# A change to a kernel

A Trainium2 kernel in raw Bass. Each change is traced through the code before it is run; then its result is given, and at the end why.

## The kernel

This version passes the check below. Parts that the changes do not touch are left out, as marked.

~~~python
from contextlib import ExitStack
import numpy as np
import concourse.bass as bass
from concourse import mybir
F32 = mybir.dt.float32
F32R = mybir.dt.float32r
# ... lines 7 to 12 stand in the diff
P = 128
NB = 4
S = 512
D = 512
C = 128
T = NB * S
TT = S // P
NT = T // P
KD = D // P
F = 256
E = 7
CAP = T // E
GE = -(-CAP // P)
GSZ = [min(P, CAP - g * P) for g in range(GE)]
# ... lines 27 to 36 stand in the diff
    with ExitStack() as stack:
        def alloc(where, name, shape, dt=F32):
            return where.enter_context(nc.sbuf_tensor(name, shape, dt))
        def sb(name, shape, dt=F32):
            return alloc(stack, name, shape, dt)
        def pair(where, name, shape):
            return [alloc(where, f"{name}_{part}", shape, F32R) for part in ("hi", "lo")]
        def sem(name):
            return stack.enter_context(nc.semaphore(name))
# ... lines 46 to 53 stand in the diff
        gt = sb("gt", [P, 2])
        eb = sb("eb", [P, E])
        w1_raw = sb("w1_raw", [P, KD, 2 * F])
        w2_raw = sb("w2_raw", [P, 2, D])
        w1s = pair(stack, "w1s", [P, KD, 2 * F])
        w2s = pair(stack, "w2s", [P, 2, D])
        w1r = [pair(stack, "w1r0", [P, KD, 2 * F])]
        w2r = [pair(stack, "w2r0", [P, 2, D])]
        xs = sb("xs", [P, NT, D])
        hT = pair(stack, "hT", [P, KD, S])
        th = sb("th", [P, 2, S])
# ... lines 65 to 115 stand in the diff
        mvx = sb("mvx", [P, TT, 2])
        vq = sb("vq", [P, TT])
        vs = sb("vs", [P, TT])
        rs = sb("rs", [P, TT])
# ... lines 120 to 122 left out
        coef = sb("coef", [P, TT])
        bnh = sb("bnh", [P, TT, 6])
        mvh = sb("mvh", [P, TT, 2])
# ... lines 126 to 137 stand in the diff
            kvc = alloc(early, "kvc", [P, TT, C])
            xT = alloc(early, "xT", [P, TT, S])
            outT = alloc(early, "outT", [P, S])
            Wk_rows = alloc(early, "Wk_rows", [P, C])
            gw_raw = alloc(early, "gw_raw", [P, KD, P])
            gw = pair(early, "gw", [P, KD, P])
            zT = alloc(early, "zT", [P, S])
        with ExitStack() as late:
            w1r.append(pair(late, "w1r1", [P, KD, 2 * F]))
            w2r.append(pair(late, "w2r1", [P, 2, D]))
            xg = [alloc(late, f"xg{i}", [P, GE, D]) for i in range(2)]
            yr = [alloc(late, f"yr{i}", [P, GE, D]) for i in range(2)]
# ... lines 150 to 156 stand in the diff
            ("ld_wk", "ld_rows", "ld_ctx", "ld_xb", "ld_w1", "ld_w2"))
        ld_x = [sem(f"ld_x{i}") for i in range(NB)]
        st_h = sem("st_h")
        st_out = sem("st_out")
        gath = [sem(f"gath{i}") for i in range(2)]
        scat = [sem(f"scat{i}") for i in range(2)]
        y_landed = sem("y_landed")
        c_pool, c_iota, c_wk, c_wkT, c_tanh, c_gw = (sem(n) for n in ("c_pool", "c_iota", "c_wk", "c_wkT", "c_tanh", "c_gw"))
        w1_hi, w1_lo, w2_hi, w2_lo = (sem(n) for n in ("w1_hi", "w1_lo", "w2_hi", "w2_lo"))
        p_ctxT, p_xT, p_kvT, p_kvc, p_outT, p_S = (sem(n) for n in
            ("p_ctxT", "p_xT", "p_kvT", "p_kvc", "p_outT", "p_S"))
        e_ctxT, e_xT, e_kvT, e_kvcT, e_kvc, e_outT = (sem(n) for n in
            ("e_ctxT", "e_xT", "e_kvT", "e_kvcT", "e_kvc", "e_outT"))
        e_ssq, e_vs, e_rs, e_scaled, e_logit, e_exp, e_vh, e_rh, e_h = (sem(n) for n in
            ("e_ssq", "e_vs", "e_rs", "e_scaled", "e_logit", "e_exp", "e_vh", "e_rh", "e_h"))
# ... lines 172 to 179 stand in the diff
        def bc(ap, shape):
# ... lines 181 to 190 stand in the diff
        @block.sync
        def _(sp):
            def row(v, n):
# ... lines 194 to 214 left out
            with sp.Fori(0, NB - 1) as b:
                sp.wait_ge(p_ctxT, b + 1)
                sp.dma_start(ctxb[:, :, :], ctx_rows[bass.ds(b + 1, 1), :, :, :].rearrange("o p t c -> (o p) t c")).then_inc(ld_ctx, 16)
                sp.wait_ge(p_xT, TT * b + TT)
                sp.dma_start(xb[:, :, :], x_rows[bass.ds(b + 1, 1), :, :, :].rearrange("o p t d -> (o p) t d")).then_inc(ld_xb, 16)
                sp.wait_ge(e_h, b + 1)
                sp.dma_start(h_rows[bass.ds(b, 1), :, :, :].rearrange("o p t d -> (o p) t d"), h[:, :, :]).then_inc(st_h, 16)
# ... lines 222 to 226 left out
            sp.dma_start(h_rows[NB - 1], h[:, :, :]).then_inc(st_h, 16)
            with sp.Fori(0, NB) as b:
                sp.wait_ge(e_y, TT * b + 2 * TT)
                sp.dma_start(out_rows[bass.ds(b, 1), :, :, :].rearrange("o p t d -> (o p) t d"),
                             xs[:, bass.ds(b * TT, TT), :]).then_inc(st_out, 16)
            w1_rows = rw1.rearrange("e (k p) f -> e p k f", p=P)
            w2_rows = rw2.rearrange("e (k p) d -> e p k d", p=P)
            with sp.Fori(1, E) as e:
                sp.wait_ge(w1_lo, W1N * e + W1N)
                sp.dma_start(w1_raw[:, :, :], w1_rows[bass.ds(e, 1), :, :, :].rearrange("o p k f -> (o p) k f")).then_inc(ld_w1, 16)
                sp.wait_ge(w2_lo, W2N * e + W2N)
                sp.dma_start(w2_raw[:, :, :], w2_rows[bass.ds(e, 1), :, :, :].rearrange("o p k d -> (o p) k d")).then_inc(ld_w2, 16)
        @block.tensor
        def _(pe):
            def transpose(out_ap, in_ap, n=P):
                return nc.tensor.transpose(out_ap, in_ap, ident[0:n, 0:n])
            def product(out_ap, pieces):
                todo = [(w[i], m[j]) for w, m in pieces for i, j in ((0, 0), (0, 1), (1, 0))]
                for n, (w, m) in enumerate(todo):
                    last = nc.tensor.matmul(out_ap, w, m, start=n == 0, stop=n == len(todo) - 1)
# ... lines 247 to 250 left out
            def context(b):
# ... lines 252 to 254 left out
                for t in range(TT):
                    last = transpose(bank[0][:, t * P:(t + 1) * P], ctxb[:, t, :])
                last.then_inc(p_ctxT, 1)
            def x_cols(b, j, bk):
                for t in range(TT):
                    last = transpose(bank[bk][:, t * P:(t + 1) * P], xb[:, t, j * P:(j + 1) * P])
                last.then_inc(p_xT, 1)
            def keys(b):
                later = not isinstance(b, int) or b > 0
# ... lines 264 to 276 left out
            def keys_back(b):
                pe.wait_ge(e_kvcT, b + 1)
                pe.wait_ge(e_xT, TT * b + 1)
                for t in range(TT):
                    last = transpose(bank[1][:, t * C:(t + 1) * C], kvcT[:, t * P:(t + 1) * P])
                last.then_inc(p_kvc, 1)
                x_cols(b, 3, 2)
            def attend(b):
                pe.wait_ge(e_kvc, b + 1)
                for j in range(TT):
                    if j != 1:
                        pe.wait_ge(e_xT, TT * b + max(j, 1) + 1)
                    last = nc.tensor.matmul(bank[3][:, :], kvc[:, j, :], xT[:, j, :], start=j == 0, stop=j == TT - 1)
                last.then_inc(p_outT, 1)
            def scores(b):
# ... lines 292 to 294 left out
            def rows_back(f):
                later = not isinstance(f, int) or f > 0
                pe.wait_ge(e_h, f + 1)
                for k in range(KD):
# ... lines 299 to 306 left out
                    for t in range(TT):
                        last = transpose(bank[HT_BANK[k]][:, t * P:(t + 1) * P], h[:, t, k * P:(k + 1) * P])
                    last.then_inc(p_hT, 1)
                pe.wait_ge(e_hT, KD * f + KD)
                pe.wait_ge(e_z, f + 1)
                product(bank[7][:, :], [(both(gw, A, k, A), both(hT, A, k, A)) for k in range(KD)]).then_inc(p_zT, 1)
            def logits(f):
                pe.wait_ge(e_zT, f + 1)
                for t in range(TT):
                    last = transpose(zps[:, t, :], zT[:, t * P:(t + 1) * P])
                last.then_inc(p_z, 1)
            def up(f):
                for half in range(2):
                    pe.wait_ge(e_y, TT * f + 3 + half)
                    for w_col, bk, done in ((F, X2_BANK[half], p_x2), (0, X1_BANK[half], p_x1)):
# ... lines 322 to 324 left out
                        product(bank[bk][:, :], [(both(w1s, A, k, col), both(hT, A, k, A)) for k in range(KD)]).then_inc(done, 1)
            def down(f, t):
                pe.wait_ge(e_glo, 2 * f + 2)
                if t == 3:
                    pe.wait_ge(e_y, TT * f + TT + 1)
                col = slice(t * P, (t + 1) * P)
                product(bank[Y_BANK[t]][:, :], [(both(gT, A, k, col), both(w2s, A, k, A)) for k in range(2)]).then_inc(p_y, 1)
            pe.wait_ge(c_pool, 4)
# ... lines 333 to 336 left out
            for b in range(2):
# ... lines 338 to 343 left out
                if b == 0:
                    scores(0)
# ... lines 346 to 348 left out
            scores(1)
            rows_back(0)
            logits(0)
            with pe.Fori(2, NB) as b:
# ... lines 353 to 356 left out
                down(b - 2, 0)
                logits(b - 1)
                more_x(b)
                down(b - 2, 1)
                keys_back(b)
                down(b - 2, 2)
                attend(b)
                down(b - 2, 3)
                scores(b)
            up(NB - 2)
            rows_back(NB - 1)
            down(NB - 2, 0)
            logits(NB - 1)
# ... lines 370 to 395 stand in the diff
                    if not isinstance(e, int) or e > 0:
                        pe.wait_ge(f_hgT, KD * e - KD + k + 1)
                    for g in range(GE):
                        last = transpose(bank[k][:, g * P:g * P + GSZ[g]], xg[par][0:GSZ[g], g, k * P:(k + 1) * P], GSZ[g])
                    last.then_inc(q_hgT, 1)
            def routed_up(e, par):
                pe.wait_ge(f_hgT, KD * e + KD)
                pe.wait_ge(w1_lo, W1N * e + 2 * W1N)
                for half in range(2):
                    for part, (w_col, done) in enumerate(((F, q_x2), (0, q_x1))):
                        bk = 2 * half + part
                        if not isinstance(e, int) or e > 0:
                            pe.wait_ge(f_y, GE * e - GE + bk + 1) if bk < GE else pe.wait_ge(f_g, 2 * e)
                        col = slice(w_col + half * P, w_col + half * P + P)
                        product(bank[4 + bk][:, 0:CAP], [(both(w1r[par], A, k, col), both(hgT, A, k, A)) for k in range(KD)]).then_inc(done, 1)
            def routed_down(e, par):
                pe.wait_ge(f_glo, 2 * e + 2)
                pe.wait_ge(w2_lo, W2N * e + 2 * W2N)
                for g in range(GE):
                    col = slice(g * P, g * P + GSZ[g])
                    product(bank[4 + g][0:GSZ[g], :], [(both(gT, A, k, col), both(w2r[par], A, k, A)) for k in range(2)]).then_inc(q_y, 1)
# ... lines 417 to 419 left out
            with pe.Fori(1, E, 2) as e:
# ... lines 421 to 428 left out
        def _(act):
            def copy(dst, src):
                return nc.scalar.activation(dst, src, ACT.Copy)
# ... lines 432 to 478 left out
            def gate_tanh(f, half):
                act.wait_ge(p_x2, 2 * f + half + 1)
                nc.scalar.activation(th[:, half, :], bank[X2_BANK[half]][:, :], ACT.Tanh, scale=0.5).then_inc(e_th, 1)
            def gate_upper(f, half):
                act.wait_ge(e_g, 2 * f + half + 1)
                copy(gT[0][:, half, :], gf[:, half, :]).then_inc(e_ghi, 1)
# ... lines 485 to 488 left out
            nc.scalar.activation(gt[:, :], gates[:, :], ACT.Tanh).then_inc(c_tanh, 1)
# ... lines 490 to 496 left out
            with act.Fori(2, NB) as b:
# ... lines 498 to 506 left out
            exps(NB - 1)
            gate_upper(NB - 2, 0)
            gate_tanh(NB - 2, 1)
# ... lines 510 to 521 stand in the diff
                    act.wait_ge(q_hgT, KD * e + k + 1)
                    copy(hgT[0][:, k, :], bank[k][:, 0:CAP]).then_inc(f_hi, 1)
            def routed_tanh(e, half):
                act.wait_ge(q_x2, 2 * e + half + 1)
                nc.scalar.activation(th[:, half, 0:CAP], bank[4 + 2 * half][:, 0:CAP], ACT.Tanh, scale=0.5).then_inc(f_th, 1)
            def routed_gate_upper(e, half):
                act.wait_ge(f_g, 2 * e + half + 1)
                copy(gT[0][:, half, 0:CAP], gf[:, half, 0:CAP]).then_inc(f_ghi, 1)
            def scaled(e, par, g):
# ... lines 531 to 537 stand in the diff
                w1, w2 = w1r[1 - par], w2r[1 - par]
                gathered_upper(e)
                for g in range(GE):
                    if not last:
# ... lines 542 to 545 left out
                if not last:
# ... lines 547 to 549 left out
                if not last:
# ... lines 551 to 553 left out
            act.wait_ge(r_idx, 1)
            expert(0, 0)
            with act.Fori(1, E - 2, 2) as e:
# ... lines 557 to 560 left out
            for g in range(GE):
                scaled(E - 1, 0, g)
        @block.gpsimd
        def _(pool):
# ... lines 565 to 582 stand in the diff
                g_.tensor_tensor(rs[:, :], vs[:, :], mhalf[:, :], ALU.pow).then_inc(e_rs, 1)
            def inverse_root_rows(b):
                pool.wait_ge(e_vh, b + 1)
                g_.tensor_tensor(rh[:, :], vh[:, :], mhalf[:, :], ALU.pow).then_inc(e_rh, 1)
            def lower_weights(n, w1, w2):
                for w, raw, pieces, hi, lo in ((w1, w1_raw, W1N, w1_hi, w1_lo), (w2, w2_raw, W2N, w2_hi, w2_lo)):
                    for k in range(pieces):
                        pool.wait_ge(hi, pieces * n + k + 1)
                        g_.tensor_tensor(w[1][:, k, :], raw[:, k, :], w[0][:, k, :].bitcast(F32), ALU.subtract).then_inc(lo, 1)
            inverse_root_scores(0)
            lower_weights(0, w1s, w2s)
            inverse_root_rows(0)
# ... lines 595 to 605 stand in the diff
                                          bounds_check=T - 1).then_inc(gath[e % 2], 16)
            rows = out.rearrange("b s d -> (b s) d")
            g_.sem_inc(y_landed, 2)
# ... lines 609 to 611 left out
            for e in range(E):
# ... lines 613 to 615 left out
                if e >= 1:
                    pool.wait_ge(scat[(e - 1) % 2], 16 * GE * ((e - 1) // 2 + 1))
                    g_.sem_inc(y_landed, 1)
                pool.wait_ge(f_y, GE * (e + 1))
                for g in range(GE):
                    g_.indirect_dma_start(rows, index(e, g), yr[e % 2][0:GSZ[g], g, :], None, bounds_check=T - 1,
                                          compute_op=ALU.add).then_inc(scat[e % 2], 16)
            for i in range(2):
                pool.wait_ge(scat[i], 16 * GE * len(range(i, E, 2)))
        @block.vector
        def _(dve):
            v = nc.vector
            def settle():
                return v.drain()
            v.sem_inc(e_y, TT)
            v.sem_inc(e_z, 1)
            def tile_of(t):
                return xs[:, t, :] if isinstance(t, int) else xs[:, bass.ds(t, 1), :].rearrange("p o d -> p (o d)")
            def x_stats(b):
# ... lines 635 to 640 left out
                v.tensor_scalar(vq[:, :], mvx[:, :, 1], EPS_LN, EPS_SIM * SIM_SCALE2, ALU.add, ALU.mult)
            def centre_keys(b):
# ... lines 643 to 645 left out
                v.tensor_scalar(kvcT[:, :], kvT[:, :], kvsum[:, 0:1], None, ALU.subtract).then_inc(e_kvcT, 1)
            def score_variance(b):
                dve.wait_ge(e_ssq, TT * b + TT)
                v.scalar_tensor_tensor(vs[:, :], ssq[:, :], 1.0 / S, vq[:, :], ALU.mult, ALU.add).then_inc(e_vs, 1)
            def softmax_inputs(b):
                dve.wait_ge(e_rs, b + 1)
                for t in range(TT):
                    v.scalar_tensor_tensor(prob[:, t, :], bank[t][:, :], rs[:, t:t + 1], gamma_b[:, :],
                                           ALU.mult, ALU.mult).then_inc(e_scaled, 1)
# ... lines 655 to 669 left out
            def row_stats(b):
# ... lines 671 to 676 left out
                v.tensor_scalar(vh[:, :], mvh[:, :, 1], EPS_LN, None, ALU.add).then_inc(e_vh, 1)
            def normalise(b):
                dve.wait_ge(e_rh, b + 1)
                if not isinstance(b, int) or b > 0:
                    dve.wait_ge(p_hT, KD * b)
                    dve.wait_ge(st_h, 16 * b)
                for t in range(TT):
                    last = v.tensor_scalar(h[:, t, :], tile_of(b * TT + t), mvh[:, t, 0:1], rh[:, t:t + 1],
                                           ALU.subtract, ALU.mult)
                last.then_inc(e_h, 1)
            def rows_lower(f):
                for k in range(KD):
                    dve.wait_ge(e_hi, KD * f + k + 1)
                    v.tensor_tensor(hT[1][:, k, :], bank[HT_BANK[k]][:, :], hT[0][:, k, :].bitcast(F32), ALU.subtract).then_inc(e_hT, 1)
            def take_logits(f):
                dve.wait_ge(p_z, f + 1)
                zt = z[:, :, f * TT:(f + 1) * TT] if isinstance(f, int) else z[:, :, bass.ds(f * TT, TT)]
                v.tensor_tensor(zt.rearrange("p e t -> p t e"), zps[:, :, 0:E], bc(eb[:, :].unsqueeze(1), [P, TT, E]), ALU.add).then_inc(e_z, 1)
            def gate(f, half):
                dve.wait_ge(e_th, 2 * f + half + 1)
                v.scalar_tensor_tensor(th[:, half, :], th[:, half, :], 1.0, bank[X2_BANK[half]][:, :], ALU.add, ALU.mult).then_inc(e_u, 1)
                settle()
                dve.wait_ge(p_x1, 2 * f + half + 1)
                v.scalar_tensor_tensor(gf[:, half, :], th[:, half, :], 0.5, bank[X1_BANK[half]][:, :], ALU.mult, ALU.mult).then_inc(e_g, 1)
            def gate_lower(f, half):
                dve.wait_ge(e_ghi, 2 * f + half + 1)
                v.tensor_tensor(gT[1][:, half, :], gf[:, half, :], gT[0][:, half, :].bitcast(F32), ALU.subtract).then_inc(e_glo, 1)
            def add_shared(f, t):
                dve.wait_ge(p_y, TT * f + t + 1)
                v.scalar_tensor_tensor(tile_of(f * TT + t), bank[Y_BANK[t]][:, :], gt[:, 1:2], tile_of(f * TT + t),
                                       ALU.mult, ALU.add).then_inc(e_y, 1)
# ... lines 708 to 727 stand in the diff
            softmax_inputs(0)
            dve.wait_ge(c_gw, 2)
            v.tensor_tensor(gw[1][:, :, :], gw_raw[:, :, :], gw[0][:, :, :].bitcast(F32), ALU.subtract).then_inc(c_gw, 1)
# ... lines 731 to 740 left out
            with dve.Fori(2, NB) as b:
# ... lines 742 to 751 left out
                add_shared(b - 2, 0)
                centre_keys(b)
                take_logits(b - 1)
                add_shared(b - 2, 1)
                add_shared(b - 2, 2)
                add_shared(b - 2, 3)
# ... lines 758 to 765 left out
            gate_lower(NB - 2, 1)
            rows_lower(NB - 1)
            add_shared(NB - 2, 0)
# ... lines 769 to 900 stand in the diff
                    v.tensor_tensor(hgT[1][:, k, :], bank[k][:, 0:CAP], hgT[0][:, k, :].bitcast(F32), ALU.subtract).then_inc(f_hgT, 1)
            def lower_w1(n, w1, k):
                dve.wait_ge(w1_hi, W1N * n + k + 1)
                v.tensor_tensor(w1[1][:, k, :], w1_raw[:, k, :], w1[0][:, k, :].bitcast(F32), ALU.subtract).then_inc(w1_lo, 1)
            def lower_w2(n, w2, k):
                dve.wait_ge(w2_hi, W2N * n + k + 1)
                v.tensor_tensor(w2[1][:, k, :], w2_raw[:, k, :], w2[0][:, k, :].bitcast(F32), ALU.subtract).then_inc(w2_lo, 1)
            def routed_gate(e, half):
                dve.wait_ge(f_th, 2 * e + half + 1)
                v.scalar_tensor_tensor(th[:, half, 0:CAP], th[:, half, 0:CAP], 1.0, bank[4 + 2 * half][:, 0:CAP],
                                       ALU.add, ALU.mult)
                settle()
                dve.wait_ge(q_x1, 2 * e + half + 1)
                v.scalar_tensor_tensor(gf[:, half, 0:CAP], th[:, half, 0:CAP], 0.5, bank[5 + 2 * half][:, 0:CAP],
                                       ALU.mult, ALU.mult).then_inc(f_g, 1)
            def routed_gate_lower(e, half):
                dve.wait_ge(f_ghi, 2 * e + half + 1)
                v.tensor_tensor(gT[1][:, half, 0:CAP], gf[:, half, 0:CAP], gT[0][:, half, 0:CAP].bitcast(F32),
                                ALU.subtract).then_inc(f_glo, 1)
            def expert(e, par):
                last = isinstance(e, int) and e == E - 1
                gathered_lower(e)
                if not last:
# ... lines 924 to 926 left out
                if not last:
# ... lines 928 to 930 left out
                if not last:
                    lower_w2(e + 2, w2r[1 - par], 0)
                routed_gate_lower(e, 1)
                if not last:
# ... lines 935 to 958 left out
~~~

## The check

Each version is built for the chip and then run in the instruction-level simulator with its race detector on. The run must end, and the outputs must be finite and agree with the reference within bounds. A version can fail by a data race, a semaphore race, a deadlock, NaN or inf, wrong values, a read of memory that it has not written, or a refusal by the build. The simulator fills memory that was never written with NaN and refuses most reads of bytes that still belong to an earlier tile.

## Change 1, to the kernel above

~~~diff
--- before.py
+++ after.py
@@ -7,6 +7,7 @@
 BF16 = mybir.dt.bfloat16
 I32 = mybir.dt.int32
 U32 = mybir.dt.uint32
+U8 = mybir.dt.uint8
 ALU = mybir.AluOpType
 ACT = mybir.ActivationFunctionType
 AX = mybir.AxisListType
@@ -27,10 +28,10 @@
 SIM_SCALE2 = 512.0
 EPS_SIM = 1e-6
 EPS_LN = 1e-5
-UNMASKED = -1e30
-DIGIT = 4
-ROUNDS = 32 // DIGIT
-CAND = 2 ** DIGIT - 1
+LEVELS = 4
+NIBBLE = 16
+CAND = NIBBLE - 1
+ROUNDS = 2 * LEVELS
 W1N, W2N = KD, 2
 NV = 5
 def build(nc, x, ctx_in, g_x, g_f, W_k, b_k, gamma, beta, gate_w, ebias, sw1, sw2, rw1, rw2, out):
@@ -46,8 +47,9 @@
         bank = [stack.enter_context(nc.psum_tensor(f"bank{i}", [P, 512], F32)) for i in range(8)]
         h_dram = nc.dram_tensor("h_rows", [T, D], F32, kind="Internal").ap()
         ident = sb("ident", [P, P])
-        lower = sb("lower", [P, P], BF16)
+        later = sb("later", [P, P], BF16)
         ones = sb("ones", [P, P], BF16)
+        minus = sb("minus", [P, P], BF16)
         WkT = sb("WkT", [P, C])
         bk_col = sb("bk_col", [P, 1])
         gates = sb("gates", [P, 2])
@@ -65,51 +67,52 @@
         gf = sb("gf", [P, 2, S])
         gT = pair(stack, "gT", [P, 2, S])
         z = sb("z", [P, E, NT])
-        zs = sb("zs", [P, E, NT])
         z2 = sb("z2", [P, E, NT])
         m1 = sb("m1", [P, NT])
         eq = sb("eq", [P, E, NT])
         key = sb("key", [P, E, NT])
-        one1 = sb("one1", [P, E, NT])
-        one2 = sb("one2", [P, E, NT])
+        one = sb("one", [P, 2, E, NT])
         mask = sb("mask", [P, E, NT])
         pref = sb("pref", [P, E, 1])
         prefi = sb("prefi", [P, E, 1], I32)
+        signs = sb("signs", [P, E, NT], I32)
+        ordered = sb("ordered", [P, E, NT], I32)
+        plane = sb("plane", [P, LEVELS, E, NT], BF16)
         wt = sb("wt", [P, E, NT])
-        thr = sb("thr", [P, E], I32)
-        digit = sb("digit", [P, CAND + 1], I32)
-        digs = sb("digs", [P, ROUNDS, CAND + 1], I32)
-        steps = sb("steps", [P, ROUNDS, CAND], I32)
-        cand = sb("cand", [P, E, CAND], I32)
-        fold = sb("fold", [P, E, CAND], I32)
-        candf = sb("candf", [P, E, CAND], I32)
-        reach = sb("reach", [P, E, CAND], I32)
-        dbits = sb("dbits", [P, E], I32)
-        above = sb("above", [P, E, NT], BF16)
-        tie = sb("tie", [P, E, NT], BF16)
-        kept = sb("kept", [P, E, NT], BF16)
-        tot = sb("tot", [P, E, NT])
-        cum = sb("cum", [P, E, NT])
-        rank = sb("rank", [P, E, NT])
+        wpart = sb("wpart", [P, E, NT], BF16)
+        high = sb("high", [P, CAND, NT], BF16)
+        low = sb("low", [P, CAND, NT], BF16)
+        rest = sb("rest", [P, E, NT], BF16)
+        above_by = sb("above_by", [P, E, NT], BF16)
+        reach = sb("reach", [P, E, CAND])
+        digit = sb("digit", [P, E])
+        flags = sb("flags", [P, 2, E, NT], BF16)
+        cum = sb("cum", [P, 2, E, NT])
+        rank = sb("rank", [P, 2, E, NT])
         room = sb("room", [P, E])
-        nofirst = sb("nofirst", [P, E, NT])
+        nofirst = sb("nofirst", [P, 2, E, NT])
+        fits = sb("fits", [P, E, NT])
+        before = sb("before", [P, E, NT])
+        kept = sb("kept", [P, E, NT])
         slot = sb("slot", [P, E, NT], I32)
-        slo = sb("slo", [P, E, NT], BF16)
         slf = sb("slf", [P, E, NT], I32)
-        slg = sb("slg", [P, E, NT])
+        slg = sb("slg", [P, E, NT], I32)
+        slgf = sb("slgf", [P, E, NT], BF16)
+        group = sb("group", [P, GE, E * NT], BF16)
+        row1 = sb("row1", [P, E, NT])
+        rowc = sb("rowc", [P, 2, E, NT])
+        srow = sb("srow", [P, 2, NT], BF16)
         iota_s = sb("iota_s", [P, P, NT], BF16)
         row_i = sb("row_i", [P, 1], I32)
         row_f = sb("row_f", [P, 1])
         tile_i = sb("tile_i", [P, NT], I32)
         tile_f = sb("tile_f", [P, NT])
-        vals = sb("vals", [P, E, NT, NV])
-        ing = sb("ing", [P, E, NT])
-        wrest = sb("wrest", [P, E, NT])
-        wpart = sb("wpart", [P, E, NT], BF16)
-        slots = sb("slots", [P, E, GE, NV])
-        tokf = sb("tokf", [P, E * GE])
-        tok = sb("tok", [P, E * GE], I32)
-        wslot = sb("wslot", [P, E * GE])
+        told = sb("told", [P, 2 * NV, E * NT], BF16)
+        ing = sb("ing", [P, GE, E * NT], BF16)
+        slots = sb("slots", [P, NV, GE * E])
+        tok = sb("tok", [P, GE * E], I32)
+        wsum = sb("wsum", [P, GE * E])
+        wslot = sb("wslot", [P, GE * E])
         kvsum = sb("kvsum", [P, 1])
         ssq = sb("ssq", [P, TT])
         bnx = sb("bnx", [P, TT, 6])
@@ -126,12 +129,12 @@
         vh = sb("vh", [P, TT])
         rh = sb("rh", [P, TT])
         with ExitStack() as early:
-            h = alloc(early, "h", [P, TT, D])
             xb = alloc(early, "xb", [P, TT, D])
             prob = alloc(early, "prob", [P, TT, S])
             ctxb = alloc(early, "ctxb", [P, TT, C])
             gamma_b = alloc(early, "gamma_b", [P, S])
             beta_b = alloc(early, "beta_b", [P, S])
+            h = alloc(early, "h", [P, TT, D])
             ctxT = alloc(early, "ctxT", [P, S])
             kvT = alloc(early, "kvT", [P, S])
             kvcT = alloc(early, "kvcT", [P, S])
@@ -150,7 +153,7 @@
             hgT = pair(late, "hgT", [P, KD, CAP])
         with ExitStack() as between:
             hot = alloc(between, "hot", [P, 2, P, NT], BF16)
-            place = alloc(between, "place", [P, E, NT, GE * NV], BF16)
+            place = alloc(between, "place", [P, 2 * NV, GE, E * NT], BF16)
             hit = alloc(between, "hit", [P, E, CAND, NT], BF16)
         block = stack.enter_context(nc.Block())
         ld_wk, ld_rows, ld_ctx, ld_xb, ld_w1, ld_w2 = (sem(n) for n in
@@ -172,8 +175,8 @@
         p_hT, p_zT, p_z, p_x2, p_x1, p_y = (sem(n) for n in ("p_hT", "p_zT", "p_z", "p_x2", "p_x1", "p_y"))
         e_hi, e_hT, e_zT, e_z, e_th, e_u, e_g, e_ghi, e_glo, e_y = (sem(n) for n in
             ("e_hi", "e_hT", "e_zT", "e_z", "e_th", "e_u", "e_g", "e_ghi", "e_glo", "e_y"))
-        r_sig, r_hit, r_cnt, r_tie, r_tieP, r_kept, r_keptP, r_hot, r_slot, r_idx = (sem(n) for n in
-            ("r_sig", "r_hit", "r_cnt", "r_tie", "r_tieP", "r_kept", "r_keptP", "r_hot", "r_slot", "r_idx"))
+        r_sig, r_one, r_told, r_hit, r_cnt, r_flags, r_flagsP, r_hot, r_slot, r_idx = (sem(n) for n in
+            ("r_sig", "r_one", "r_told", "r_hit", "r_cnt", "r_flags", "r_flagsP", "r_hot", "r_slot", "r_idx"))
         q_hgT, q_x2, q_x1, q_y = (sem(n) for n in ("q_hgT", "q_x2", "q_x1", "q_y"))
         f_hi, f_hgT, f_th, f_g, f_ghi, f_glo, f_y = (sem(n) for n in
             ("f_hi", "f_hgT", "f_th", "f_g", "f_ghi", "f_glo", "f_y"))
@@ -181,10 +184,9 @@
             return ap.broadcast_to(shape)
         counts = bank[7][:, 0:E * CAND]
         zps = bank[7][:, :].rearrange("p (t e) -> p t e", e=P)
-        prefix_ps = bank[7][:, 128:128 + E * NT]
-        total_ps = bank[7][:, 256:256 + E * NT]
-        slots_ps = bank[7][:, 384:384 + E * GE * NV]
-        above_ps = bank[0][:, 0:E * NT]
+        total_ps = bank[7][:, 0:2 * E * NT]
+        prefix_ps = bank[7][:, 2 * E * NT:4 * E * NT]
+        slots_ps = bank[0][:, 0:NV * GE * E]
         HT_BANK = (4, 6, 5, 4)
         X2_BANK, X1_BANK = (5, 6), (4, 5)
         Y_BANK = (6, 4, 5, 6)
@@ -370,26 +372,27 @@
             for t in range(1, TT):
                 down(NB - 2, t)
             up(NB - 1)
-            for t in range(TT):
-                down(NB - 1, t)
-            with pe.Fori(0, ROUNDS) as r:
-                pe.wait_ge(r_hit, r + 1)
+            def count(r):
+                for half in range(2):
+                    pe.wait_ge(r_hit, 2 * r + half + 1)
+                    for t in range(half * NT // 2, (half + 1) * NT // 2):
+                        last = nc.tensor.matmul(counts, ones[:, :], hit[:, :, :, t], start=t == 0, stop=t == NT - 1)
+                last.then_inc(r_cnt, 1)
+            for r in range(ROUNDS):
+                count(r)
+                if r < TT:
+                    down(NB - 1, r)
+            pe.wait_ge(r_flags, 1)
+            both_flags = flags[:, :, :, :].rearrange("p a e t -> p (a e t)")
+            nc.tensor.matmul(total_ps, ones[:, :], both_flags, start=True, stop=True)
+            nc.tensor.matmul(prefix_ps, later[:, :], both_flags, start=True, stop=True).then_inc(r_flagsP, 1)
+            for c in range(2):
+                pe.wait_ge(r_hot, c + 1)
                 for t in range(NT):
-                    last = nc.tensor.matmul(counts, ones[:, :], hit[:, :, :, t], start=t == 0, stop=t == NT - 1)
-                last.then_inc(r_cnt, 1)
-            for given, flags, done in ((r_tie, tie, r_tieP), (r_kept, kept, r_keptP)):
-                pe.wait_ge(given, 1)
-                flat = flags[:, :, :].rearrange("p e t -> p (e t)")
-                if flags is tie:
-                    nc.tensor.matmul(above_ps, ones[:, :], above[:, :, :].rearrange("p e t -> p (e t)"), start=True, stop=True)
-                nc.tensor.matmul(prefix_ps, lower[:, :], flat, start=True, stop=True)
-                nc.tensor.matmul(total_ps, ones[:, :], flat, start=True, stop=True).then_inc(done, 1)
-            for e in range(E):
-                pe.wait_ge(r_hot, e + 1)
-                for t in range(NT):
-                    last = nc.tensor.matmul(slots_ps[:, e * GE * NV:(e + 1) * GE * NV], hot[:, e % 2, :, t], place[:, e, t, :],
-                                            start=t == 0, stop=t == NT - 1)
-                last.then_inc(r_slot, 1)
+                    last = nc.tensor.matmul(slots_ps, hot[:, c, :, t],
+                                            place[:, c * NV:(c + 1) * NV, :, :].rearrange("p n g (e t) -> p (n g e) t", t=NT)[:, :, t],
+                                            start=c == 0 and t == 0, stop=c == 1 and t == NT - 1)
+            last.then_inc(r_slot, 1)
             def gathered(e, par):
                 pe.wait_ge(gath[par], (e - par) * (8 * GE) + 16 * GE)
                 for k in range(KD):
@@ -510,12 +513,12 @@
             gate_upper(NB - 2, 1)
             rows_upper(NB - 1)
             gate_tanh(NB - 1, 0)
+            act.wait_ge(e_z, NB + 1)
+            nc.scalar.activation(wt[:, :, :].rearrange("p e t -> p (e t)"), z[:, :, :].rearrange("p e t -> p (e t)"),
+                                 ACT.Tanh, scale=0.5).then_inc(r_sig, 1)
             gate_upper(NB - 1, 0)
             gate_tanh(NB - 1, 1)
             gate_upper(NB - 1, 1)
-            act.wait_ge(e_z, NB + 1)
-            nc.scalar.activation(wt[:, :, :].rearrange("p e t -> p (e t)"), z[:, :, :].rearrange("p e t -> p (e t)"),
-                                 ACT.Tanh, scale=0.5).then_inc(r_sig, 1)
             upper_weights(1, w1r[0], w2r[0])
             def gathered_upper(e):
                 for k in range(KD):
@@ -531,7 +534,7 @@
                 if g == 0:
                     act.wait_ge(y_landed, e + 1)
                 act.wait_ge(q_y, GE * e + g + 1)
-                w = wslot[0:GSZ[g], e * GE + g:e * GE + g + 1] if isinstance(e, int) else wslot[0:GSZ[g], bass.ds(e * GE + g, 1)]
+                w = wslot[0:GSZ[g], g * E + e:g * E + e + 1] if isinstance(e, int) else wslot[0:GSZ[g], bass.ds(e + g * E, 1)]
                 nc.scalar.activation(yr[par][0:GSZ[g], g, :], bank[4 + g][0:GSZ[g], :], ACT.Copy, scale=w).then_inc(f_y, 1)
             def expert(e, par):
                 first, last = isinstance(e, int) and e == 0, isinstance(e, int) and e == E - 1
@@ -565,18 +568,23 @@
             g_ = nc.gpsimd
             g_.memset(ident[:, :], 0.0)
             g_.memset(ones[:, :], 1.0).then_inc(c_pool, 1)
+            g_.memset(minus[:, :], -1.0)
             g_.memset(mhalf[:, :], -0.5).then_inc(c_pool, 1)
             g_.memset(gw_raw[:, :, :], 0.0).then_inc(c_gw, 1)
             g_.drain()
             g_.affine_select(out=ident[:, :], in_=ident[:, :], compare_op=ALU.not_equal, fill=1.0, base=0,
                              pattern=[[-1, P]], channel_multiplier=1).then_inc(c_pool, 1)
-            g_.affine_select(out=lower[:, :], in_=ones[:, :], compare_op=ALU.is_gt, fill=0.0, base=0,
-                             pattern=[[1, P]], channel_multiplier=-1).then_inc(c_pool, 1)
+            g_.affine_select(out=later[:, :], in_=minus[:, :], compare_op=ALU.is_ge, fill=0.0, base=0,
+                             pattern=[[-1, P]], channel_multiplier=1).then_inc(c_pool, 1)
             g_.iota(prefi[:, :, 0], [[-1, E]], base=E, channel_multiplier=0).then_inc(c_iota, 1)
             g_.iota(row_i[:, :], [[0, 1]], base=0, channel_multiplier=1).then_inc(c_iota, 1)
             g_.iota(tile_i[:, :], [[1, NT]], base=0, channel_multiplier=0).then_inc(c_iota, 1)
-            g_.iota(digit[:, :], [[1, CAND + 1]], base=0, channel_multiplier=0).then_inc(c_iota, 1)
-            g_.iota(iota_s[:, :, :], [[1, P], [0, NT]], base=0, channel_multiplier=0,
+            for step, dst in ((NIBBLE, high), (1, low)):
+                g_.iota(dst[:, :, :], [[step, CAND], [0, NT]], base=step, channel_multiplier=0,
+                        allow_small_or_imprecise_dtypes=True).then_inc(c_iota, 1)
+            g_.iota(group[:, :, :], [[1, GE], [0, E * NT]], base=0, channel_multiplier=0,
+                    allow_small_or_imprecise_dtypes=True).then_inc(c_iota, 1)
+            g_.iota(iota_s[:, :, :], [[1, P], [0, NT]], base=1, channel_multiplier=0,
                     allow_small_or_imprecise_dtypes=True).then_inc(c_iota, 1)
             def inverse_root_scores(b):
                 pool.wait_ge(e_vs, b + 1)
@@ -595,11 +603,29 @@
             with pool.Fori(1, NB) as b:
                 inverse_root_scores(b)
                 inverse_root_rows(b)
+            pool.wait_ge(r_one, 1)
+            def tell(n, ap):
+                told_n = told[:, :, :].rearrange("p (c n) (e t) -> p n c e t", n=NV, t=NT)[:, n, :, :, :]
+                return g_.tensor_tensor(told_n, one[:, :, :, :], ap, ALU.mult)
+            tell(0, bc(tile_f[:, :].unsqueeze(1).unsqueeze(1), [P, 2, E, NT]))
+            tell(1, bc(row_f[:, :].unsqueeze(1).unsqueeze(1), [P, 2, E, NT]))
+            pool.wait_ge(r_sig, 1)
+            g_.tensor_scalar(wt[:, :, :], wt[:, :, :], 0.5, 0.5, ALU.mult, ALU.add)
+            g_.drain()
+            g_.tensor_scalar(wt[:, :, :], wt[:, :, :], gt[:, 1:2], None, ALU.mult)
+            g_.drain()
+            for i in range(3):
+                g_.tensor_copy(wpart[:, :, :], wt[:, :, :])
+                g_.drain()
+                last = tell(2 + i, bc(wpart[:, :, :].unsqueeze(1), [P, 2, E, NT]))
+                g_.tensor_tensor(wt[:, :, :], wt[:, :, :], wpart[:, :, :], ALU.subtract)
+                g_.drain()
+            last.then_inc(r_told, 1)
             lower_weights(1, w1r[0], w2r[0])
             pool.wait_ge(st_h, 16 * NB)
             pool.wait_ge(r_idx, 1)
             def index(e, g):
-                return bass.IndirectOffsetOnAxis(ap=tok[0:GSZ[g], e * GE + g:e * GE + g + 1].bitcast(U32), axis=0)
+                return bass.IndirectOffsetOnAxis(ap=tok[0:GSZ[g], g * E + e:g * E + e + 1].bitcast(U32), axis=0)
             def gather(e):
                 for g in range(GE):
                     g_.indirect_dma_start(xg[e % 2][0:GSZ[g], g, :], None, h_dram, index(e, g),
@@ -708,20 +734,13 @@
             dve.wait_ge(ld_x[0], 16)
             x_stats(0)
             centre_keys(0)
-            dve.wait_ge(c_iota, 5)
+            dve.wait_ge(c_iota, 7)
             v.tensor_copy(pref[:, :, :], prefi[:, :, :])
             v.tensor_copy(row_f[:, :], row_i[:, :])
             v.tensor_copy(tile_f[:, :], tile_i[:, :])
-            v.memset(nofirst[:, :, :], 1.0)
-            v.memset(thr[:, :], -2 ** 31)
-            for r in range(ROUNDS):
-                v.tensor_scalar(digs[:, r, :], digit[:, :], 32 - DIGIT * (r + 1), None, ALU.logical_shift_left)
-            settle()
-            v.memset(nofirst[:, :, 0:1], 0.0)
-            v.tensor_tensor(steps[:, :, :], digs[:, :, 1:], digs[:, :, 0:CAND], ALU.bitwise_xor)
-            settle()
-            v.tensor_copy(vals[:, :, :, 0], bc(tile_f[:, :].unsqueeze(1), [P, E, NT]))
-            v.tensor_copy(vals[:, :, :, 1], bc(row_f[:, :].unsqueeze(2), [P, E, NT]))
+            v.memset(nofirst[:, :, :, :], 1.0)
+            settle()
+            v.memset(nofirst[:, :, :, 0:1], 0.0)
             dve.wait_ge(ld_rows, 16 * 6)
             dve.wait_ge(c_tanh, 1)
             score_variance(0)
@@ -769,132 +788,106 @@
             take_logits(NB - 1)
             for t in range(1, TT):
                 add_shared(NB - 2, t)
+            settle()
+            v.tensor_scalar(signs[:, :, :], z[:, :, :].bitcast(I32), 31, -2 ** 31, ALU.arith_shift_right, ALU.bitwise_or)
+            settle()
+            v.tensor_tensor(ordered[:, :, :], z[:, :, :].bitcast(I32), signs[:, :, :], ALU.bitwise_xor)
+            def per_token(ap):
+                return bc(ap.unsqueeze(1), [P, E, NT])
+            def choose(src, dst):
+                v.tensor_reduce(m1[:, :], src[:, :, :].rearrange("p e t -> p t e"), AX.X, ALU.max)
+                settle()
+                v.tensor_tensor(eq[:, :, :], src[:, :, :], per_token(m1[:, :]), ALU.is_equal)
+                settle()
+                v.tensor_tensor(key[:, :, :], eq[:, :, :], bc(pref[:, :, :], [P, E, NT]), ALU.mult)
+                settle()
+                v.tensor_reduce(m1[:, :], key[:, :, :].rearrange("p e t -> p t e"), AX.X, ALU.max)
+                settle()
+                v.tensor_tensor(dst, key[:, :, :], per_token(m1[:, :]), ALU.is_equal)
+                settle()
+            choose(z, one[:, 0, :, :])
+            v.scalar_tensor_tensor(z2[:, :, :], one[:, 0, :, :], -3.0e38, z[:, :, :], ALU.mult, ALU.add)
+            settle()
+            choose(z2, one[:, 1, :, :])
+            v.tensor_tensor(mask[:, :, :], one[:, 0, :, :], one[:, 1, :, :], ALU.add).then_inc(r_one, 1)
+            settle()
+            v.tensor_tensor(plane[:, :, :, :].rearrange("p l e t -> p l (e t)"),
+                            ordered[:, :, :].bitcast(U8).rearrange("p e (t l) -> p l (e t)", l=LEVELS),
+                            bc(mask[:, :, :].rearrange("p e t -> p (e t)").unsqueeze(1), [P, LEVELS, E * NT]), ALU.mult)
+            settle()
             for half in range(2):
                 gate(NB - 1, half)
                 gate_lower(NB - 1, half)
-            for t in range(TT):
-                add_shared(NB - 1, t)
-            def per_token(ap):
-                return bc(ap.unsqueeze(1), [P, E, NT])
-            def choose(src, one):
-                v.tensor_reduce(m1[:, :], src[:, :, :].rearrange("p e t -> p t e"), AX.X, ALU.max)
-                settle()
-                v.tensor_tensor(eq[:, :, :], src[:, :, :], per_token(m1[:, :]), ALU.is_equal)
-                settle()
-                v.tensor_tensor(key[:, :, :], eq[:, :, :], bc(pref[:, :, :], [P, E, NT]), ALU.mult)
-                settle()
-                v.tensor_reduce(m1[:, :], key[:, :, :].rearrange("p e t -> p t e"), AX.X, ALU.max)
-                settle()
-                v.tensor_tensor(one[:, :, :], key[:, :, :], per_token(m1[:, :]), ALU.is_equal)
-                settle()
-            settle()
-            choose(z, one1)
-            v.scalar_tensor_tensor(z2[:, :, :], one1[:, :, :], -3.0e38, z[:, :, :], ALU.mult, ALU.add)
-            settle()
-            choose(z2, one2)
-            v.tensor_tensor(mask[:, :, :], one1[:, :, :], one2[:, :, :], ALU.add)
-            settle()
-            v.tensor_tensor(zs[:, :, :], z[:, :, :], mask[:, :, :], ALU.mult)
-            v.tensor_scalar(key[:, :, :], mask[:, :, :], -1.0, -UNMASKED, ALU.add, ALU.mult)
-            settle()
-            v.tensor_tensor(zs[:, :, :], zs[:, :, :], key[:, :, :], ALU.add)
-            dve.wait_ge(r_sig, 1)
-            v.tensor_scalar(wt[:, :, :], wt[:, :, :], 0.5, 0.5, ALU.mult, ALU.add)
-            settle()
-            v.scalar_tensor_tensor(wt[:, :, :], wt[:, :, :], gt[:, 1:2], mask[:, :, :], ALU.mult, ALU.mult)
-            settle()
-            def as_float(dst, tmp, src):
-                v.tensor_scalar(tmp, src, 31, 0x7FFFFFFF, ALU.arith_shift_right, ALU.bitwise_and)
-                settle()
-                v.tensor_tensor(dst, src, tmp, ALU.bitwise_xor)
-                settle()
-            def round_of(r, steps_r):
-                v.tensor_tensor(hit[:, :, :, :], bc(zs[:, :, :].unsqueeze(2), [P, E, CAND, NT]),
-                                bc(candf[:, :, :].bitcast(F32).unsqueeze(3), [P, E, CAND, NT]), ALU.is_ge).then_inc(r_hit, 1)
-                dve.wait_ge(r_cnt, r + 1)
-                v.tensor_scalar(reach[:, :, :].rearrange("p e c -> p (e c)"), counts, float(CAP), -1.0, ALU.is_ge, ALU.mult)
-                settle()
-                v.tensor_tensor(reach[:, :, :], reach[:, :, :], bc(steps_r, [P, E, CAND]), ALU.bitwise_and)
-                settle()
-                v.tensor_reduce(dbits[:, :], reach[:, :, :], AX.X, ALU.bitwise_xor)
-                settle()
-                v.tensor_tensor(thr[:, :], thr[:, :], dbits[:, :], ALU.bitwise_xor)
-                settle()
-            def candidates(digs_r):
-                v.tensor_tensor(candf[:, :, :], bc(thr[:, :].unsqueeze(2), [P, E, CAND]), bc(digs_r, [P, E, CAND]), ALU.bitwise_xor)
-                settle()
-            candidates(digs[:, 0:1, 1:])
-            as_float(candf[:, :, :], fold[:, :, :], candf[:, :, :])
-            round_of(0, steps[:, 0:1, :])
-            as_float(thr[:, :], dbits[:, :], thr[:, :])
-            with dve.Fori(1, ROUNDS) as r:
-                candidates(digs[:, bass.ds(r, 1), 1:])
-                round_of(r, steps[:, bass.ds(r, 1), :])
             def per_expert(ap):
                 return bc(ap.unsqueeze(2), [P, E, NT])
+            def find_digit(r, scores, thresholds, step):
+                for half in range(2):
+                    ts = slice(half * NT // 2, (half + 1) * NT // 2)
+                    v.tensor_tensor(hit[:, :, :, ts], bc(scores[:, :, ts].unsqueeze(2), [P, E, CAND, NT // 2]),
+                                    bc(thresholds[:, :, ts].unsqueeze(1), [P, E, CAND, NT // 2]), ALU.is_ge).then_inc(r_hit, 1)
+                if 1 <= r <= TT:
+                    add_shared(NB - 1, r - 1)
+                dve.wait_ge(r_cnt, r + 1)
+                v.tensor_scalar(reach[:, :, :].rearrange("p e c -> p (e c)"), counts, float(CAP), float(step), ALU.is_ge, ALU.mult)
+                settle()
+                v.tensor_reduce(digit[:, :], reach[:, :, :], AX.X, ALU.add)
+                settle()
+            for l in range(LEVELS):
+                if l == 0:
+                    scores = plane[:, LEVELS - 1, :, :]
+                else:
+                    v.scalar_tensor_tensor(rest[:, :, :], above_by[:, :, :], 512.0, plane[:, LEVELS - 1 - l, :, :], ALU.mult, ALU.add)
+                    settle()
+                    scores = rest[:, :, :]
+                find_digit(2 * l, scores, high, NIBBLE)
+                v.tensor_tensor(rest[:, :, :], scores, per_expert(digit[:, :]), ALU.subtract)
+                settle()
+                find_digit(2 * l + 1, rest[:, :, :], low, 1)
+                if l < LEVELS - 1:
+                    v.tensor_tensor(above_by[:, :, :], rest[:, :, :], per_expert(digit[:, :]), ALU.subtract)
+                    settle()
+            v.tensor_tensor(flags[:, 0, :, :], rest[:, :, :], per_expert(digit[:, :]), ALU.is_gt)
+            v.tensor_tensor(flags[:, 1, :, :], rest[:, :, :], per_expert(digit[:, :]), ALU.is_equal).then_inc(r_flags, 1)
             def flat(ap):
-                return ap.rearrange("p e t -> p (e t)")
-            def running(flags_total):
-                v.tensor_copy(flat(tot[:, :, :]), flags_total)
-                settle()
-                v.tensor_tensor_scan(flat(cum[:, :, :]), flat(nofirst[:, :, :]), flat(tot[:, :, :]), 0.0, ALU.mult, ALU.add)
-                settle()
-                v.tensor_tensor(cum[:, :, :], cum[:, :, :], tot[:, :, :], ALU.subtract)
-                settle()
-                v.tensor_tensor(flat(rank[:, :, :]), flat(cum[:, :, :]), prefix_ps, ALU.add)
-                settle()
-            v.tensor_tensor(above[:, :, :], zs[:, :, :], per_expert(thr[:, :].bitcast(F32)), ALU.is_gt)
-            v.tensor_tensor(tie[:, :, :], zs[:, :, :], per_expert(thr[:, :].bitcast(F32)), ALU.is_equal).then_inc(r_tie, 1)
-            dve.wait_ge(r_tieP, 1)
-            v.tensor_reduce(room[:, :], above_ps.rearrange("p (e t) -> p e t", t=NT), AX.X, ALU.add)
-            settle()
-            v.tensor_scalar(room[:, :], room[:, :], -1.0, float(CAP), ALU.mult, ALU.add)
-            running(total_ps)
-            v.tensor_tensor(key[:, :, :], rank[:, :, :], per_expert(room[:, :]), ALU.is_lt)
-            settle()
-            v.tensor_tensor(key[:, :, :], key[:, :, :], tie[:, :, :], ALU.mult)
-            settle()
-            v.tensor_tensor(kept[:, :, :], key[:, :, :], above[:, :, :], ALU.add).then_inc(r_kept, 1)
-            v.tensor_copy(wrest[:, :, :], wt[:, :, :])
-            settle()
-            for i in range(3):
-                v.tensor_copy(wpart[:, :, :], wrest[:, :, :])
-                settle()
-                v.tensor_copy(vals[:, :, :, 2 + i], wpart[:, :, :])
-                v.tensor_tensor(wrest[:, :, :], wrest[:, :, :], wpart[:, :, :], ALU.subtract)
-                settle()
-            dve.wait_ge(r_keptP, 1)
-            running(total_ps)
-            v.tensor_copy(slot[:, :, :], rank[:, :, :])
+                return ap.rearrange("p a e t -> p (a e t)")
+            dve.wait_ge(r_flagsP, 1)
+            v.tensor_tensor_scan(flat(cum[:, :, :, :]), flat(nofirst[:, :, :, :]), total_ps, 0.0, ALU.mult, ALU.add)
+            settle()
+            v.tensor_tensor(flat(rank[:, :, :, :]), flat(cum[:, :, :, :]), prefix_ps, ALU.add)
+            v.tensor_scalar(room[:, :], cum[:, 0, :, NT - 1], -1.0, float(CAP), ALU.mult, ALU.add)
+            settle()
+            v.tensor_tensor(before[:, :, :], rank[:, 1, :, :], per_expert(room[:, :]), ALU.min)
+            v.tensor_tensor(fits[:, :, :], rank[:, 1, :, :], per_expert(room[:, :]), ALU.is_lt)
+            settle()
+            v.tensor_tensor(slot[:, :, :], rank[:, 0, :, :], before[:, :, :], ALU.add)
+            v.tensor_tensor(fits[:, :, :], fits[:, :, :], flags[:, 1, :, :], ALU.mult)
             settle()
             v.tensor_scalar(slf[:, :, :], slot[:, :, :], P - 1, None, ALU.bitwise_and)
-            v.tensor_scalar(slot[:, :, :], slot[:, :, :], 7, None, ALU.logical_shift_right)
-            settle()
-            v.tensor_copy(slg[:, :, :], slot[:, :, :])
-            v.scalar_tensor_tensor(key[:, :, :], slf[:, :, :], 1.0, kept[:, :, :], ALU.add, ALU.mult)
-            settle()
-            v.tensor_scalar(slo[:, :, :], key[:, :, :], -1.0, None, ALU.add)
-            for g in range(GE):
-                v.tensor_scalar(ing[:, :, :], slg[:, :, :], float(g), None, ALU.is_equal)
-                settle()
-                v.tensor_tensor(place[:, :, :, g * NV:(g + 1) * NV].rearrange("p e t n -> p (e t) n"),
-                                vals[:, :, :, :].rearrange("p e t n -> p (e t) n"),
-                                bc(flat(ing[:, :, :]).unsqueeze(2), [P, E * NT, NV]), ALU.mult)
-                settle()
-            dve.wait_ge(st_h, 16 * NB)
-            for e in range(E):
-                if e >= 2:
-                    dve.wait_ge(r_slot, e - 1)
-                v.tensor_tensor(hot[:, e % 2, :, :], bc(slo[:, e:e + 1, :], [P, P, NT]), iota_s[:, :, :],
+            v.tensor_scalar(slg[:, :, :], slot[:, :, :], 7, None, ALU.logical_shift_right)
+            v.tensor_tensor(kept[:, :, :], fits[:, :, :], flags[:, 0, :, :], ALU.add)
+            settle()
+            v.scalar_tensor_tensor(row1[:, :, :], slf[:, :, :], 1.0, kept[:, :, :], ALU.add, ALU.mult)
+            v.tensor_copy(slgf[:, :, :], slg[:, :, :])
+            settle()
+            v.tensor_tensor(rowc[:, :, :, :], one[:, :, :, :], bc(row1[:, :, :].unsqueeze(1), [P, 2, E, NT]), ALU.mult)
+            v.tensor_tensor(ing[:, :, :], bc(slgf[:, :, :].rearrange("p e t -> p (e t)").unsqueeze(1), [P, GE, E * NT]),
+                            group[:, :, :], ALU.is_equal)
+            settle()
+            v.tensor_reduce(srow[:, :, :], rowc[:, :, :, :].rearrange("p c e t -> p c t e"), AX.X, ALU.max)
+            dve.wait_ge(r_told, 1)
+            v.tensor_tensor(place[:, :, :, :], bc(told[:, :, :].unsqueeze(2), [P, 2 * NV, GE, E * NT]),
+                            bc(ing[:, :, :].unsqueeze(1), [P, 2 * NV, GE, E * NT]), ALU.mult)
+            settle()
+            for c in range(2):
+                v.tensor_tensor(hot[:, c, :, :], bc(srow[:, c:c + 1, :], [P, P, NT]), iota_s[:, :, :],
                                 ALU.is_equal).then_inc(r_hot, 1)
-            dve.wait_ge(r_slot, E)
-            v.tensor_copy(slots[:, :, :, :].rearrange("p e g n -> p (e g n)"), slots_ps)
-            settle()
-            sl = slots[:, :, :, :].rearrange("p e g n -> p (e g) n")
-            v.scalar_tensor_tensor(tokf[:, :], sl[:, :, 0], float(P), sl[:, :, 1], ALU.mult, ALU.add)
-            v.tensor_reduce(wslot[:, :], sl[:, :, 2:NV], AX.X, ALU.add)
-            settle()
-            v.tensor_copy(tok[:, :], tokf[:, :]).then_inc(r_idx, 1)
+            dve.wait_ge(r_slot, 1)
+            v.tensor_copy(slots[:, :, :].rearrange("p n g -> p (n g)"), slots_ps)
+            settle()
+            v.scalar_tensor_tensor(tok[:, :], slots[:, 0, :], float(P), slots[:, 1, :], ALU.mult, ALU.add)
+            v.tensor_tensor(wsum[:, :], slots[:, 2, :], slots[:, 3, :], ALU.add)
+            settle()
+            v.tensor_tensor(wslot[:, :], wsum[:, :], slots[:, 4, :], ALU.add).then_inc(r_idx, 1)
             def gathered_lower(e):
                 for k in range(KD):
                     dve.wait_ge(f_hi, KD * e + k + 1)
~~~

### Trace

1. Hunks in order.
- Constants: adds U8; LEVELS=4, NIBBLE=16, CAND=15, ROUNDS=8.
- `lower` becomes `later`, and `minus` is added. The router buffers are replaced.
- `h` moves behind `beta_b` in `early`; `place` is reshaped in `between`.
- Semaphores r_one, r_told, r_flags, r_flagsP replace r_tie/r_kept and their P forms.
- total_ps and prefix_ps sit in bank 7 at 0:224 and 224:448; slots_ps is bank 0, 0:105.
- PE: `count` interleaved with `down(NB-1, r)`, then flags, then one slot group.
- ACT: the `wt` tanh moves earlier; `wslot` is indexed g*E+e.
- Pool: new constants, `tell`, `wt` arithmetic, `tok` index g*E+e.
- DVE: byte-plane selection, removal of the `st_h` wait, new slot code.

2. Space. E*NT=112, GE=3, CAP=292. Replaced router buffers go from about 11.3 KB to about 15.6 KB, so the total is formed.
- ident through eb: 1840. Weights, xs, hT, th, gf, gT: 126976. z through wt: 3704. New router buffers: 15612. iota_s and row/tile: 4232. Statistics: about 420, with three small lines left out.
- Stack: about 152784. `early` is 57856; `late` is 49152+9344=58496.
- Total about 211280, roughly 211700 with 32-byte padding. The Trainium skill's SBUF page gives 224−16 KiB = 212992. It fits with over 1 KB spare.

3. Does `between` now hit live bytes? hot is 8192, place 10*3*112*2=6720, hit 3360, so it ends at 18272. `early` begins xb 0–8192, prob to 16384, ctxb to 18432, gamma_b and beta_b to 22528, then h to 30720. `hit` (14912–18272) covers only the prob tail and ctxb. Their last users precede `take_logits(NB - 1)`, whose `dve.wait_ge(p_z, f + 1)` follows the PE transposes. h is not touched, so the removed `dve.wait_ge(st_h, 16 * NB)` is not needed for hot.

4. That wait also stood before r_idx, hence before `late` writes. Which `late` bytes meet h at 22528–30720? w2r1 lo is 20480–24576 and xg0 is 24576–30720. xg0 is gathered after `pool.wait_ge(st_h, 16 * NB)`. The w2r1 lo write is DVE `lower_w2` after `gathered_lower(e)`, which waits f_hi; ACT raises f_hi after q_hgT, and PE raises that after `gath`, issued behind the Pool's st_h wait. The chain orders the store first.

5. Constants. Iotas: prefi, row_i, tile_i, high, low, group, iota_s = 7, matching `dve.wait_ge(c_iota, 7)`. c_pool still totals 4. `minus` is written, then `g_.drain()`, then read. `later` is also a name inside `keys` and `rows_back`, but local there, so `later[:, :]` on PE reaches the tensor.

6. Keys. `signs` is 0x80000000 for nonnegative z and all ones for negative, so `ordered` is an unsigned monotone key. As bytes, [P,7,64] splits to l with step 1 and (e t) with step 4; byte 3 is highest. 0..255 is exact in bf16. An unselected token gets 0 in every plane.

7. Digits. Round 0 compares with 16..240; `reach` is 16 or 0, and its sum is the high nibble. Round 1 uses 1..15 on `rest`. Then above_by is 0 for ties, positive above, negative below. Does bf16 rounding break `above_by*512 + byte`? A tie is exactly its byte; above is at least 512, and after subtracting 240 and 15 remains positive; below is at most −256. Signs survive, growing to about 255*512^3, well in range. The last level ends in `is_gt` and `is_equal` against the low digit, as required.

8. Round synchronisation. r=0: DVE raises r_hit to 1, 2; PE reads t 0–7 at 1 and 8–15 at 2, then r_cnt=1. DVE rewrites hit only after `dve.wait_ge(r_cnt, r + 1)`, and PE rewrites counts only after the next r_hit, behind a drain of the counts read. r=4 needs 9 and 10; r=7 needs 15 and 16, and r_cnt ends at 8.

9. Can the interleaving deadlock? `add_shared(NB-1, 0)` runs in round 1, after hit; PE issues `down(NB-1, 0)` after count(0), so p_y=13 arrives. `down(NB-1, 3)` waits e_y ≥ 4*3+5=17, which is 4+12+1, met by that first addition in round 1. Round 4 takes `down 3`, issued after count(3). No cycle. Banks 6, 4, 5, 6 differ from bank 7, and the reuse of bank 6 is under the same e_y wait.

10. Pool. `pool.wait_ge(r_one, 1)` comes from the mask instruction, after settled writes of both `one` halves. wt comes through r_sig; ACT waits e_z=5, the initial 1 plus four batches. Each wpart is copied, drained, told, subtracted and drained before reuse. r_told sits on the last tell; earlier tells lie before drains. Neither r_one nor r_sig depends on r_told, so DVE's later wait resolves.

11. Prefixes. `later` is −1 where p ≥ j, so prefix_ps is minus the flags from row j on. The inclusive scan plus that gives the exclusive rank; nofirst zeroes t=0 in both flag halves. The scan and the addition each read one PSUM tensor. room is CAP minus the above count. slot = rank0 + min(rank1, room) numbers kept tokens without gaps.

12. `total_ps` overlays counts; PE waits r_flags, after the counts read settled. The prefix matmul's start clears only bits, as the Trainium skill's PSUM page states, and the total is already complete.

13. Slots. told row c*5+n, place [10,3,112], moving columns 5*3*7=105 with step 16, matching `slots` [5,21]. hot matches srow against 1..128; an unkept token has 0 and matches none. For c=0, t=0 start; c=1, t=15 stop: one group in bank 0, last read long before by softmax code. tok and wslot use g*E+e in both consumers, the dynamic one `bass.ds(e + g*E, 1)` included.

14. Could empty slots repeat token 0? Only if an expert has under 292 choices; 4096 choices over 7 experts average 585. The input lines are not printed, so this stays a small risk.

15. `srow` is a bf16 `tensor_reduce`, but by `ALU.max` on integers up to 128, so nothing accumulates or rounds. The int immediate −2**31 fits int32 beside a bitwise op.

16. No fault follows. The riskiest access is the `late` write over h without DVE's st_h wait, closed by `pool.wait_ge(st_h, 16 * NB)` through gath, q_hgT and f_hi. The remaining doubts are a builder check on the bf16 reduce and the near-full SBUF. The forecast is a pass.

Verdict before the run: it passes the check (chance of passing: 77 in 100).

### Result

The version passed the check.

## Why change 1 passed

A near version failed with a data race:

~~~text
RaceCondition: Single-core race (core 0)
READ(z) without proper synchronization with prior op WRITE(z) which is DVE instruction #225, but this READ is only synchronized with DVE instructions through #224.
Prior Instruction I-2312 : DVE TensorTensor wait:S[p_z]>=4 out=[dt.float32@z_set+12:[[112, 128], [1, 4], [16, 7]]] in=[dt.float32@bank7_set:[[512, 128], [128, 4], [1, 7]], dt.float32@eb_set:[[7, 128], [0, 4], [1, 7]]] op=AluOpType.add  update:S[e_z]++1
[cut]
~~~

From that version to this one:

~~~diff
--- before.py
+++ after.py
@@ -789,4 +789,5 @@
             for t in range(1, TT):
                 add_shared(NB - 2, t)
+            settle()
             v.tensor_scalar(signs[:, :, :], z[:, :, :].bitcast(I32), 31, -2 ** 31, ALU.arith_shift_right, ALU.bitwise_or)
             settle()
~~~

The easiest place to break is the first read of `z` in the new router code. `take_logits(NB - 1)` writes the last four token columns of `z`, three `add_shared(NB - 2, t)` calls follow, and then `signs` reads all of `z` on the same DVE queue. Only the `settle()` in front of `v.tensor_scalar(signs[:, :, :], z[:, :, :].bitcast(I32), ...)` completes the write first.

The near version lacks exactly that line. Its message names the write: DVE #225, waiting `p_z>=4`, output at `z_set+12`, so columns 12 to 15, batch 3. It does not name the reader; it is likely the `signs` instruction, the first DVE read of `z` after it. The reader is ordered only through #224. The `add_shared` waits on `p_y` do not cover #225.

The rule comes from the message: same-queue order does not synchronise a read with a write. The VectorE page agrees that same-engine read-after-write needs a semaphore, but also measured that one intervening DVE op removes the staleness. Three stand here, so harm on a chip is not shown.

In the old kernel the drains inside `gate(NB - 1, half)` already stood between this write and the first `choose`, as did the bare `settle()` before `choose(z, one1)`; the change moved the reads in front of those `gate` calls, so a `settle()` of its own is needed there.

The trace in hindsight. The forecast was right. The decisive point is missing, though: step 6 takes up `signs` and the key arithmetic without asking what orders the read of `z` after `take_logits(NB - 1)`, and step 16 names the bytes of `h` as the riskiest access instead. The pass settles the doubts step 16 left open, the bf16 `tensor_reduce` by max and the nearly full SBUF, as far as build and simulator go, and the small risk in step 14 for this run's inputs. Step 2 allowed for three left-out lines; steps 3 and 13 rested on left-out lines for the last users of `prob`, `ctxb` and bank 0.

To carry over. When a block of DVE work is moved up next to the producer of its input, check that a drain, or a semaphore wait that covers that write, stands between the write and the first moved read, even on the same queue and with other instructions between.
